# A change to a kernel

A Trainium2 kernel in raw Bass. Each change is traced through the code before it is run; then its result is given, and at the end why.

## The inputs

The reference program's inputs, by name, type and shape:

~~~text
x: float32 [4, 1024, 256]
cond_1024: float32 [4, 256]
ctx_1024: float32 [4, 64, 256]
L0_xcond_w_ada: float32 [256, 2304]
L0_xcond_b_ada: float32 [2304]
L0_xcond_w_qkv: float32 [256, 768]
L0_xcond_b_qkv: float32 [768]
L0_xcond_w_so: float32 [256, 256]
L0_xcond_b_so: float32 [256]
L0_xcond_w_q: float32 [256, 256]
L0_xcond_b_q: float32 [256]
L0_xcond_w_kv: float32 [256, 512]
L0_xcond_b_kv: float32 [512]
L0_xcond_w_co: float32 [256, 256]
L0_xcond_b_co: float32 [256]
L0_xcond_w_m1: float32 [256, 2048]
L0_xcond_b_m1: float32 [2048]
L0_xcond_w_m2: float32 [1024, 256]
L0_xcond_b_m2: float32 [256]
L1_xcond_Wq: float32 [256, 256]
L1_xcond_bq: float32 [256]
L1_xcond_Wkv: float32 [256, 512]
L1_xcond_bkv: float32 [512]
L1_xcond_Wp: float32 [256, 256]
L1_xcond_bp: float32 [256]
L1_xcond_Wss_q: float32 [256, 512]
L1_xcond_bss_q: float32 [512]
L1_xcond_Wss_kv: float32 [256, 512]
L1_xcond_bss_kv: float32 [512]
~~~

## The kernel

This version passes the check below. Parts that the changes do not touch are left out, as marked.

~~~python
from contextlib import ExitStack
import concourse.bass as bass
from concourse import mybir
F32 = mybir.dt.float32
F32R = mybir.dt.float32r
BF16 = mybir.dt.bfloat16
ALU = mybir.AluOpType
ACT = mybir.ActivationFunctionType
AX_X = mybir.AxisListType.X
P = 128
B, L, C = 4, 1024, 256
LC = 64
H, D = 16, 16
SHIFT = 64
HID = 1024
TOPK = 16
KC = C // P
HPC = P // D
PAIRS = H // 2
W = 4
BT = W * P
BLKS = L // BT
J = HID // P
# ... lines 24 to 26 left out
MSA, MCA, MLP, XQ, XKV = range(5)
NMOD = 5
CB = {}
_at = 0
for _name, _n in (("shift", NMOD * KC), ("scale", NMOD * KC), ("qk", 2 * KC), ("q2", KC), ("k0", KC),
                  ("m1", 2 * J), ("q3", KC), ("k1", KC)):
    CB[_name] = _at
    _at += _n
# ... lines 35 to 45 stand in the diff
            yield ("kT", a, c)
        for u in range(B // 2):
            yield ("vc", a, u)
def in_loop():
    def transposed(n, b):
        for c in range(KC):
            yield ("T", n, b, c)
    def qk_in(b):
# ... lines 54 to 143 left out
NB = 8
# ... lines 145 to 147 left out
PRE = list(before_loop())
# ... lines 149 to 152 left out
PLACE = {key: (n % NB, n // NB) for n, key in enumerate(PRE)}
# ... lines 154 to 157 left out
class Chain:
    def __init__(self, eng, sem):
        self.eng, self.sem, self.n = eng, sem, 0
    def step(self, instruction):
        self.n += 1
        instruction.then_inc(self.sem, 1)
    def wait(self):
        self.eng.wait_ge(self.sem, self.n)
# ... lines 166 to 169 left out
def build(nc, t_in, out):
    ctx = ExitStack()
    with ctx:
        def sb(name, shape, dt=F32):
            return ctx.enter_context(nc.sbuf_tensor(name, shape, dt))
        def sem(name):
            return ctx.enter_context(nc.semaphore(name))
        gate_d = nc.dram_tensor("gate_rows", [B, 3 * C], F32, kind="Internal").ap()
        kbd_d = nc.dram_tensor("keys_by_head", [2, B, P, KC * HPC * LC], F32, kind="Internal").ap()
        vbd_d = nc.dram_tensor("values_by_pair", [2, B, P, C], F32, kind="Internal").ap()
# ... lines 180 to 186 left out
        w_m2 = sb("w_m2", [P, J, C])
        chan = sb("chan", [P, NCB])
        rows = sb("rows", [P, 5, C])
        gate = sb("gate", [P, 3, C])
        gated_bias = sb("gated_bias", [P, 3, C])
        mod = sb("mod", [P, 2, NMOD, KC, B])
        cur = sb("cur", [P, 2, NMOD, KC])
        cur_msa = sb("cur_msa", [P, 2, KC])
# ... lines 195 to 200 stand in the diff
        minus_half = sb("minus_half", [P, W])
        xin = sb("xin", [P, W, C])
        x = sb("x", [P, BLKS, W, C])
        xh = sb("xh", [P, W, C])
        hT = sb("hT", [P, KC, BT])
        qk = sb("qk", [P, 2 * KC, BT])
        qr = sb("qr", [P, KC, BT], F32R)
        q_by_head = sb("q_by_head", [P, 2, HPC, KC, P])
# ... lines 209 to 211 left out
        oT = sb("oT", [P, KC, BT])
        stats = sb("stats", [P, W, 6])
        mv = sb("mv", [P, W, 2])
        veps = sb("veps", [P, W])
        rstd = sb("rstd", [P, W])
        negm = sb("negm", [P, W, H])
        mst = sb("mst", [P, W, P], BF16)
        mTs = sb("mTs", [P, BT], BF16)
        rden = sb("rden", [P, 2, BT])
# ... lines 221 to 224 left out
        kbd1r = sb("kbd1r", [P, KC, HPC * LC], F32R)
# ... lines 226 to 228 left out
        pT_self = pT.rearrange("p (n h q) -> p n h q", n=2, h=H)
        pT_cross = pT.rearrange("p (h q) -> p h q", h=PAIRS)
        S = arena[:, 4096:8192].rearrange("p (t n) -> p t n", t=W)
        hid = arena[:, 8192:12288].rearrange("p (j n) -> p j n", j=J)
        kT = hid[:, 0:KC, :]
        sa = rden
        q2T = hT
        def input_of(n, b):
            return qk[:, KC:, :] if (n, b) == (1, 1) else hT
        at = [0]
        def early(n):
            at[0] += n
            return arena[:, at[0] - n:at[0]]
        w_ada = early(KC * 9 * C).rearrange("p (k n) -> p k n", k=KC)
        w_ss = [early(KC * 2 * C).rearrange("p (k n) -> p k n", k=KC) for _ in range(2)]
        w_kv = [early(KC * 2 * C).rearrange("p (k n) -> p k n", k=KC) for _ in range(2)]
# ... lines 245 to 265 stand in the diff
        s_silu_c = sem("condition_silu_done")
        s_mod = sem("modulations_done")
        s_gate = sem("gate_rows_done")
        s_src2 = sem("context_doubled")
        s_keys = sem("early_keys_done")
        s_keys_stored = sem("early_keys_stored")
        s_vals = sem("early_values_done")
        s_gate_stored = sem("gate_rows_stored")
        s_zero = sem("head_blocks_zeroed")
        s_const_ready = sem("constants_rounded")
        s_half = sem("exponent_set")
        s_xin = sem("x_loaded")
# ... lines 278 to 284 left out
        s_rstd = sem("rstd_done")
# ... lines 286 to 298 left out
        s_store = [sem("stored0"), sem("stored1")]
        s_held = {nc.vector: sem("vector_held"), nc.gpsimd: sem("gpsimd_held")}
        s_dve, s_act, s_pool = sem("vector_step"), sem("scalar_step"), sem("gpsimd_step")
        def hold(eng):
            eng.sem_inc(s_held[eng], 1)
        def ps(key):
            return bank[PLACE[key][0]][:]
        def fill_wait(pe, key, it):
            b, n = PLACE[key]
            if n:
                pe.wait_ge(drained[b], it * ROUNDS[b] + n)
        def filled_wait(eng, key, it, ago=0):
            b, n = PLACE[key]
            eng.wait_ge(filled[b], it * ROUNDS[b] + (n + 1 - ago * ROUNDS[b]))
        def drained_wait(eng, key, it, ago=0):
            b, n = PLACE[key]
            eng.wait_ge(drained[b], it * ROUNDS[b] + (n + 1 - ago * ROUNDS[b]))
        def fill(ins, key):
            ins.then_inc(filled[PLACE[key][0]], 1)
        def drain(ins, key):
            ins.then_inc(drained[PLACE[key][0]], 1)
# ... lines 320 to 324 left out
            return it * NLN + (LN[n, b] + 3)
        def tiles_no(n, b, it, t, ago=0):
            return it * (NLN * W) + ((LN[n, b] - ago * NLN) * W + B // 2 + W + t + 1)
        MOD_OF = {1: MSA, 2: MCA, 3: MLP, 4: XQ}
        TILES = BLKS * W
        block = ctx.enter_context(nc.Block())
        @block.sync
        def _(sp):
# ... lines 333 to 349 stand in the diff
            sp.wait_ge(s_gate, 2)
            sp.dma_start(gate_d, gate_out).then_inc(s_gate_stored, 16)
            for a in range(2):
                for b in range(B):
                    sp.wait_ge(s_keys, a * B + b + 1)
                    sp.dma_start(kbd_d[a, b].rearrange("p (c n) -> p c n", c=KC), keys_out[b]).then_inc(s_keys_stored, 16)
            sp.wait_ge(s_gate_stored, 16)
            sp.wait_ge(s_keys_stored, 2 * B * 16)
# ... lines 358 to 366 stand in the diff
                        filled_wait(sp, ("B", b, w - 2, 3), it)
                    elif w == 0:
                        drained_wait(sp, ("qk", b, KC - 1), it, 0 if b else 1)
                    for h in range(HPC):
                        r = slice(h * D, (h + 1) * D)
                        sp.dma_start(q_by_head[r, w % 2, h, :, :], qk[r, 0:KC, w * P:(w + 1) * P]).then_inc(s_qbh[w % 2], 16)
                def load(dst, src, done):
                    sp.dma_start(dst, src).then_inc(done, 16)
                def of_batch(a):
                    return a[bass.ds(it, 1)].rearrange("a p n -> (a p) n")
                load_q(0, 0)
                load_q(0, 1)
                filled_wait(sp, ("y", 4, 1, 1), it, 1)
                load(gate[:].rearrange("p g n -> p (g n)"), gate_d[bass.ds(it, 1), :].to_broadcast([P, 3 * C]), s_g)
                load(w_so[:], wv("w_so"), s_wso)
                load(kbd[:].rearrange("p c n -> p (c n)"), of_batch(kbd_d[0]), s_kv0)
                load(vbd0[:].rearrange("p c n -> p (c n)"), of_batch(vbd_d[0]), s_kv0)
                load_q(0, 2)
                sp.wait_ge(s_xb, it * NLN + BIAS[1, 0] + 2)
                load(xin[:, 0:W - 1, :], x_d[bass.ds(it * L + BT + SHIFT, BT - P), :].rearrange("(t p) n -> p t n", p=P), s_xin)
                load(xin[0:P - SHIFT, W - 1, :], x_d[bass.ds(it * L + L - P + SHIFT, P - SHIFT), :], s_xin)
                load(xin[P - SHIFT:P, W - 1, :], x_d[bass.ds(it * L, SHIFT), :], s_xin)
                load_q(0, 3)
                load(w_co[:], wv("w_co"), s_wco)
                load_q(1, 0)
                load_q(1, 1)
                load(w_m2[:], wv("w_m2"), s_wm2)
                load_q(1, 2)
                load_q(1, 3)
                if more:
                    sp.wait_ge(s_xb, it * NLN + BIAS[1, 1] + 2)
                    load_x_first(it * L + L)
# ... lines 399 to 405 stand in the diff
            sp.wait_ge(s_store[0], (B + 1) * 16)
            sp.wait_ge(s_store[1], (3 * B + 1) * 16)
        @block.gpsimd
        def _(pool):
            own = Chain(pool, s_pool)
            def rstd_of(n, eps):
                hold(pool)
                own.step(nc.gpsimd.tensor_scalar(veps[:, 0:n], mv[:, 0:n, 1], eps, 0.0, ALU.add, ALU.add))
                own.wait()
                nc.gpsimd.tensor_tensor(rstd[:, 0:n], veps[:, 0:n], minus_half[:, 0:n], ALU.pow).then_inc(s_rstd, 1)
            own.step(nc.gpsimd.memset(minus_half[:], -0.5))
            own.wait()
            nc.gpsimd.memset(q_by_head[:, 0], 0.0).then_inc(s_zero, 1)
# ... lines 419 to 427 stand in the diff
            def keys_by_head(b, w, it, ago=0):
                if w >= 2:
                    filled_wait(pool, ("A", b, w - 2, 3), it)
                else:
                    drained_wait(pool, ("qk", b, 2 * KC - 1), it, ago)
                for c in range(KC):
                    i = nc.gpsimd.tensor_tensor(k_by_head[:, w % 2, c], kT[:, c, w * P:(w + 1) * P].unsqueeze(1).to_broadcast([P, HPC, P]),
                                                head_mask[:].unsqueeze(2).to_broadcast([P, HPC, P]), ALU.mult)
                i.then_inc(s_kbh, 1)
            def one_pass(it, more):
                def add_bias(n, b):
                    pool.wait_ge(s_xh, tiles_no(n, b, it, W - 1, 1 if (n, b) == (1, 0) else 0))
                    src = x[:, b]
                    if n == 1:
                        src = xin[:]
                        pool.wait_ge(s_store[b], it * (48 if b else 16) + 16)
                    row = rows[:, 1, :] if n == 4 else gated_bias[:, n - 1, :]
                    nc.gpsimd.tensor_tensor(x[:, b], src, row.unsqueeze(1).to_broadcast([P, W, C]), ALU.add).then_inc(s_xb, 1)
# ... lines 446 to 451 left out
                def subtract_max(b, t):
# ... lines 453 to 455 left out
                    nc.gpsimd.tensor_tensor(eS[:], S[:, t, :].rearrange("p (h n) -> p h n", h=H),
                                            top[:, :, 0:1].to_broadcast([P, H, LC]), ALU.subtract).then_inc(s_dif, 1)
                keys_by_head(0, 2, it)
                pool.wait_ge(s_g, it * 16 + 16)
                nc.gpsimd.tensor_tensor(gated_bias[:], gate[:], rows[:, 2:5, :], ALU.mult).then_inc(s_gated, 1)
# ... lines 461 to 481 left out
                for t in range(W):
                    subtract_max(1, t)
                    if t == 0:
                        pool.wait_ge(s_kv1, it * 32 + 32)
                        hold(pool)
                        nc.gpsimd.tensor_scalar(kbd1r[:], kbd[:], 1.0, 0.0, ALU.mult, ALU.add).then_inc(s_kr, 1)
# ... lines 488 to 495 left out
                drained_wait(pool, ("y", 4, 0, 1), it)
                pool.dma_start(out[bass.ds(it * L + SHIFT, BT), :].rearrange("(t p) n -> p t n", p=P), x[:, 0]).then_inc(s_store[0], 16)
                if more:
                    keys_by_head(0, 1, it)
                drained_wait(pool, ("y", 4, 1, 1), it)
                pool.dma_start(out[bass.ds(it * L + BT + SHIFT, BT - P), :].rearrange("(t p) n -> p t n", p=P),
                               x[:, 1, 0:W - 1, :]).then_inc(s_store[1], 16)
                pool.dma_start(out[bass.ds(it * L + L - P + SHIFT, P - SHIFT), :], x[0:P - SHIFT, 1, W - 1, :]).then_inc(s_store[1], 16)
# ... lines 504 to 509 stand in the diff
                one_pass(it, True)
            one_pass(B - 1, False)
# ... lines 512 to 518 stand in the diff
                    act.wait_ge(s_mod, 2)
                    for c in range(KC):
                        filled_wait(act, ("Tc", c), 0)
                        for b in range(B):
                            r = slice(b * LC, (b + 1) * LC)
                            i = nc.scalar.activation(modT[:, c, r], ps(("Tc", c))[:, r], ACT.Identity,
                                                     bias=mod[:, 0, XKV, c, b:b + 1], scale=mod[:, 1, XKV, c, b:b + 1])
                        drain(i, ("Tc", c))
                    act.wait_ge(s_keys, B)
                for c in range(KC):
                    filled_wait(act, ("kT", a, c), 0)
                    n = CB["k0" if a == 0 else "k1"] + c
                    drain(nc.scalar.activation(keysT[:, c, :], ps(("kT", a, c))[:, 0:B * LC], ACT.Identity,
                                               bias=chan[:, n:n + 1]), ("kT", a, c))
            nc.scalar.preload_act_table_set("natural_log_exp_and_others")
            def modulated(n, b, it):
                table = cur_msa if n == 1 else cur[:, :, MOD_OF[n]]
                for c in range(KC):
                    filled_wait(act, ("T", n, b, c), it)
                    drain(nc.scalar.activation(input_of(n, b)[:, c, :], ps(("T", n, b, c)), ACT.Identity,
                                               bias=table[:, 0, c:c + 1], scale=table[:, 1, c:c + 1]), ("T", n, b, c))
            def biased(dst, key, n, it):
                filled_wait(act, key, it)
                drain(nc.scalar.activation(dst, ps(key), ACT.Identity, bias=chan[:, n:n + 1]), key)
            def both(dst, rounded, key, n, it):
                filled_wait(act, key, it)
                nc.scalar.activation(rounded, ps(key), ACT.Identity, bias=chan[:, n:n + 1])
                drain(nc.scalar.activation(dst, ps(key), ACT.Identity, bias=chan[:, n:n + 1]), key)
# ... lines 547 to 555 left out
            def one_pass(it, more):
                def project_q2(b):
                    filled_wait(act, ("q2", b, KC - 1), it)
                    for c in range(KC):
                        biased(q2T[:, c, :], ("q2", b, c), CB["q2"] + c, it)
                def self_denominator(b, w):
                    filled_wait(act, ("PV", b, w), it)
                    if w >= 2:
                        drained_wait(act, ("PV", b, w - 2), it)
                    r = rden[:, w % 2, 0:KC * P]
                    own.step(nc.scalar.activation(r, ps(("PV", b, w))[:, KC * P:], ACT.Ln))
                    own.wait()
                    nc.scalar.activation(r, r, ACT.Exp, scale=-1.0).then_inc(s_rd1, 1)
                def window(b, w):
                    key = ("mT", b, w)
                    filled_wait(act, key, it)
                    drain(nc.scalar.activation(mTs[:, w * P:(w + 1) * P], ps(key)[:, 0:P // 2].bitcast(BF16), ACT.Copy), key)
                    for g in range(4):
                        key = ("B", b, w, g)
                        filled_wait(act, key, it)
# ... lines 576 to 582 left out
                def take_scores(b):
                    for t in range(W):
                        for c in range(KC):
                            key = ("S", b, t, c)
                            filled_wait(act, key, it)
                            drain(nc.scalar.activation(S[:, t, c * BT:(c + 1) * BT], ps(key), ACT.Copy), key)
                def take_probs(b, tiles):
                    for t in tiles:
                        for c in range(KC):
                            key = ("TP", b, t, c)
                            filled_wait(act, key, it)
                            drain(nc.scalar.activation(pT_cross[:, 4 * c:4 * c + 4, t * P:(t + 1) * P],
                                                       ps(key).rearrange("p (h q) -> p h q", h=4), ACT.Copy), key)
                def cross_denominator(n, b):
                    for c in range(KC):
                        key = ("D", n, b, c)
                        filled_wait(act, key, it)
                        drain(nc.scalar.activation(rden[:, c, :], ps(key), ACT.Ln), key)
                        drained_wait(act, key, it)
                        nc.scalar.activation(rden[:, c, :], rden[:, c, :], ACT.Exp, scale=-1.0).then_inc(s_rd, 1)
                def silu(b, j):
                    if j >= 2:
                        drained_wait(act, ("ub", b, j - 2), it)
                    key = ("ua", b, j)
                    filled_wait(act, key, it)
                    drain(nc.scalar.activation(sa[:, j % 2, :], ps(key), ACT.Silu, bias=chan[:, CB["m1"] + j:CB["m1"] + j + 1]), key)
# ... lines 609 to 612 left out
                def last_scores(b):
                    key = ("mT3", b)
                    filled_wait(act, key, it)
                    drain(nc.scalar.activation(mTs[:], ps(key)[:, 0:BT // 2].bitcast(BF16), ACT.Copy), key)
                    for p in range(PAIRS):
                        key = ("B3", b, p)
                        filled_wait(act, key, it)
# ... lines 620 to 657 left out
                modulated(3, 1, it)
                for j in range(J):
                    silu(1, j)
                nc.scalar.preload_act_table_set("natural_log_exp_and_others")
                cross_denominator(4, 0)
                last_in(1)
                if more:
                    next_first(it)
                last_scores(1)
                cross_denominator(4, 1)
                own.restart()
            next_first(-1)
            with act.Fori(0, B - 1) as it:
                one_pass(it, True)
            one_pass(B - 1, False)
        @block.vector
        def _(dve):
            own = Chain(dve, s_dve)
            def moments_of(src, tiles):
                for t in tiles:
                    i = nc.vector.bn_stats(stats[:, t, :], src[:, t, :])
                own.step(i)
            def moments_done(n):
                own.wait()
                for t in range(n):
                    i = nc.vector.bn_aggr(mv[:, t, :], stats[:, t, :])
                i.then_inc(s_mv, 1)
# ... lines 685 to 733 stand in the diff
                for b in range(B):
                    for c in range(KC):
                        i = nc.vector.tensor_tensor(
                            keys_out[b][:, c, :].rearrange("p (h n) -> p h n", h=HPC),
# ... lines 738 to 743 stand in the diff
                    v = v_out[:, a, 2 * u:2 * u + 2, :]
                    drain(nc.vector.tensor_tensor(v, ps(key).rearrange("p (b n) -> p b n", b=2),
                                                  vrow[a].unsqueeze(1).to_broadcast([P, 2, C]), ALU.add), key)
                    drained_wait(dve, key, 0)
# ... lines 748 to 754 stand in the diff
                    key = ("y", n, b, u)
                    filled_wait(dve, key, it)
                    v = x[:, b, 2 * u:2 * u + 2, :]
                    drain(nc.vector.tensor_tensor(v, ps(key).rearrange("p (t n) -> p t n", t=2), v, ALU.add), key)
                    if after:
                        drained_wait(dve, key, it)
                        after(u)
            def layer_norm(n, b, it):
                if n == 1:
                    src = xin[:]
                    dve.wait_ge(s_xin, it * 64 + 64 + (0 if b else 16))
                    moments(src, W)
                else:
                    src = x[:, b]
                    residual(n - 1, b, it, lambda u: moments_of(src, range(2 * u, 2 * u + 2)))
                    moments_done(W)
                normalise_for(n, b, it)
            def normalise_for(n, b, it):
                src = xin[:] if n == 1 else x[:, b]
# ... lines 774 to 780 stand in the diff
                    filled_wait(dve, key, it)
                    for i in range(2):
                        dst = vpad[:, 2 * u + i].rearrange("p h (s n) -> p h s n", n=D)[:, :, 0:4:3, :]
                        ins = nc.vector.tensor_tensor(
                            dst, ps(key)[:, i * C:(i + 1) * C].rearrange("p (h s n) -> p h s n", s=2, n=D),
                            rows[:, 0, :].rearrange("p (h s n) -> p h s n", s=2, n=D), ALU.add)
                    drain(ins, key)
            def first_keys_by_head(b, it):
                for c in range(KC):
                    drained_wait(dve, ("qk", b, KC + c), it)
                    i = nc.vector.tensor_tensor(k_by_head[:, 0, c], kT[:, c, 0:P].unsqueeze(1).to_broadcast([P, HPC, P]),
                                                head_mask[:].unsqueeze(2).to_broadcast([P, HPC, P]), ALU.mult)
                i.then_inc(s_kbh0, 1)
            def msa_modulations(batch):
                nc.vector.tensor_copy(cur_msa[:].unsqueeze(3), mod[:, :, MSA, :, bass.ds(batch, 1)]).then_inc(s_cur_msa, 1)
            def one_pass(it, more):
                def split_max(slot, done):
                    own.step(nc.vector.tensor_copy(mst[:, slot, 0:H], negm[:, slot]))
                    own.wait()
                    nc.vector.tensor_tensor(mst[:, slot, H:2 * H], negm[:, slot], mst[:, slot, 0:H], ALU.subtract).then_inc(done, 1)
                def window_max(b, w):
                    for g in range(4):
                        key = ("A", b, w, g)
                        filled_wait(dve, key, it)
                        drain(nc.vector.tensor_reduce(negm[:, w, 4 * g:4 * g + 4], ps(key).rearrange("p (h n) -> p h n", h=4),
                                                      AX_X, ALU.max, negate=True), key)
                    drained_wait(dve, ("A", b, w, 3), it)
# ... lines 808 to 813 left out
                def cross_divide(n, b):
                    for c in range(KC):
                        key = ("O", n, b, c)
                        filled_wait(dve, key, it)
                        dve.wait_ge(s_rd, (it * 4 + {(2, 0): 0, (2, 1): 1, (4, 0): 2, (4, 1): 3}[n, b]) * KC + c + 1)
                        drain(nc.vector.tensor_tensor(oT[:, c, :], ps(key), rden[:, c, :], ALU.mult), key)
                def topk_step(b, t, s):
                    Sh = S[:, t, :].rearrange("p (h n) -> p h n", h=H)
                    if s == 0:
                        drained_wait(dve, ("S", b, t, KC - 1), it)
                    elif s == 1:
                        dve.wait_ge(s_top8, it * TILES + b * W + t + 1)
                    if s:
                        own.wait()
# ... lines 828 to 832 left out
                    for h in range(H):
                        eight = top[:, h, 0:8] if s < 2 else top[:, h, 8:16]
                        src = Sh[:, h, :] if s < 2 else left[:, h, :]
# ... lines 836 to 843 left out
                def gated_linear(b, j):
                    drained_wait(dve, ("ua", b, j), it)
                    key = ("ub", b, j)
                    filled_wait(dve, key, it)
                    n = CB["m1"] + J + j
                    drain(nc.vector.scalar_tensor_tensor(hid[:, j, :], ps(key), chan[:, n:n + 1], sa[:, j % 2, :],
                                                         ALU.add, ALU.mult), key)
                def last_max(b):
                    for t in range(W):
                        for c in range(KC):
                            key = ("A3", b, t, c)
                            filled_wait(dve, key, it)
                            drain(nc.vector.tensor_reduce(negm[:, t, HPC * c:HPC * (c + 1)], ps(key).rearrange("p (h n) -> p h n", h=HPC),
                                                          AX_X, ALU.max, negate=True), key)
                        drained_wait(dve, ("A3", b, t, KC - 1), it)
                        split_max(t, s_mst3)
                nc.vector.tensor_copy(cur[:].rearrange("p s m c -> p (s m c)").unsqueeze(2),
                                      mod[:].rearrange("p s m c b -> p (s m c) b")[:, :, bass.ds(it, 1)]).then_inc(s_cur, 1)
# ... lines 862 to 911 left out
                layer_norm(4, 1, it)
                cross_divide(4, 0)
                if more:
                    msa_modulations(it + 1)
                    layer_norm(1, 0, it)
                residual(4, 0, it)
                last_max(1)
                if more:
                    first_keys_by_head(0, it)
                cross_divide(4, 1)
                if more:
# ... lines 923 to 930 stand in the diff
            with dve.Fori(0, B - 1) as it:
                one_pass(it, True)
            one_pass(B - 1, False)
        @block.tensor
        def _(pe):
            def mm(dst, lhsT, rhs, start, stop):
                return nc.tensor.matmul(dst, lhsT, rhs, start=start, stop=stop)
            def layer_inputs(n, b, outputs, it):
                for first in range(0, len(outputs), 2):
                    for k in range(KC):
                        if first == 0:
                            drained_wait(pe, ("T", n, b, k), it)
                        for key, w, at in outputs[first:first + 2]:
                            if k == 0:
                                fill_wait(pe, key, it)
                            i = mm(ps(key), w[:, k, at:at + P], input_of(n, b)[:, k, :], k == 0, k == KC - 1)
                            if k == KC - 1:
                                fill(i, key)
            def channels(key, dst, weights, rhs, it):
                fill_wait(pe, key, it)
# ... lines 951 to 984 stand in the diff
                src = (srcT, modT)[a]
                for c in range(KC):
                    key = ("kT", a, c)
                    fill(channels(key, ps(key)[:, 0:B * LC], lambda k: w_kv[a][:, k, c * P:(c + 1) * P],
                                  lambda k: src[:, k, :], 0), key)
                pe.wait_ge(s_src2, a + 1)
                for u in range(B // 2):
                    key = ("vc", a, u)
                    for i_ in range(2):
                        i = channels(key, ps(key)[:, i_ * C:(i_ + 1) * C],
                                     lambda k: src2[:, k, 2 * u + i_].rearrange("p d n -> p (d n)"),
                                     lambda k: w_kv[a][:, k, C:2 * C], 0)
                    fill(i, key)
            pe.wait_ge(s_weights, 5 * 16)
            def transposed(n, b, it):
                for c in range(KC):
                    key = ("T", n, b, c)
                    fill_wait(pe, key, it)
# ... lines 1003 to 1018 left out
            def one_pass(it, more):
                def scores_for_max(b, w):
# ... lines 1021 to 1024 left out
                    for g in range(4):
                        key = ("A", b, w, g)
                        fill_wait(pe, key, it)
                        c, h = g // 2, (g % 2) * 4
                        fill(mm(ps(key), qr[:, c, w * P:(w + 1) * P], k_by_head[:, w % 2, c, h:h + 4, :], True, True), key)
                def scores_minus_max(b, w):
                    key = ("mT", b, w)
                    fill_wait(pe, key, it)
# ... lines 1033 to 1035 left out
                    for g in range(4):
                        key = ("B", b, w, g)
                        fill_wait(pe, key, it)
                        c, h = g // 2, (g % 2) * 4
                        mm(ps(key), kT[:, c, w * P:(w + 1) * P], q_by_head[:, w % 2, h:h + 4, c, :], True, False)
                        if g == 0:
                            drained_wait(pe, ("mT", b, w), it)
# ... lines 1043 to 1046 left out
                def window_values(b, w):
                    key = ("PV", b, w)
                    fill_wait(pe, key, it)
                    drained_wait(pe, ("B", b, w, 3), it)
# ... lines 1051 to 1060 left out
                def project(n, b):
                    w, src, chunks = {1: (w_so, oT, KC), 2: (w_co, oT, KC), 3: (w_m2, hid, J), 4: (w_p, oT, KC)}[n]
                    if n <= 3:
                        pe.wait_ge(s_gated, it * 4 + n + 1)
                    if n == 1:
                        drained_wait(pe, ("PV", b, W - 1), it)
                    elif n == 3:
                        drained_wait(pe, ("ub", b, J - 1), it)
                    else:
                        drained_wait(pe, ("O", n, b, KC - 1), it)
                    for u in range(2):
                        key = ("y", n, b, u)
                        fill_wait(pe, key, it)
# ... lines 1074 to 1079 left out
                def windows(b):
                    drained_wait(pe, ("v", b, 1), it, 0 if b else 1)
# ... lines 1082 to 1093 left out
                def scores(b, tiles):
                    if b == 0:
                        pe.wait_ge(s_kv0, it * 32 + 32)
                    drained_wait(pe, ("q2", b, KC - 1), it)
                    for t in tiles:
                        for c in range(KC):
                            key = ("S", b, t, c)
                            fill_wait(pe, key, it)
                            fill(mm(ps(key), q2T[:, c, t * P:(t + 1) * P], kbd[:, c, :], True, True), key)
                def values(n, b):
                    vals = vbd0 if n == 2 else vbd1
                    drained_wait(pe, ("TP", b, W - 1, KC - 1) if n == 2 else ("B3", b, PAIRS - 1), it)
                    for c in range(KC):
                        key = ("D", n, b, c)
                        fill_wait(pe, key, it)
# ... lines 1109 to 1112 left out
                        fill_wait(pe, key, it)
# ... lines 1114 to 1116 left out
                def probs(b, tiles):
                    for t in tiles:
                        pe.wait_ge(s_prob, it * TILES + b * W + t + 2)
                        for c in range(KC):
                            key = ("TP", b, t, c)
                            fill_wait(pe, key, it)
                            for p in range(4):
                                at = (4 * c + p) * P
# ... lines 1125 to 1133 left out
                def last_for_max(b):
                    pe.wait_ge(s_kr, it + 1)
                    drained_wait(pe, ("q3", b, KC - 1), it)
                    for t in range(W):
                        for c in range(KC):
                            key = ("A3", b, t, c)
                            fill_wait(pe, key, it)
                            fill(mm(ps(key), qr[:, c, t * P:(t + 1) * P], kbd1r[:, c, :], True, True), key)
                def last_scores(b):
                    def pair_rows(p):
                        at = 2 * p * P + P - LC
                        return head_rows[:].rearrange("p h n -> p (h n)")[:, at:at + 2 * LC]
                    def products(p):
                        key = ("B3", b, p)
                        fill_wait(pe, key, it)
# ... lines 1149 to 1155 left out
                    fill_wait(pe, key, it)
# ... lines 1157 to 1160 left out
                    drained_wait(pe, key, it)
# ... lines 1162 to 1206 left out
            def pass_over(key, it):
                fill_wait(pe, key, it)
                pe.sem_inc(filled[PLACE[key][0]], 1)
                pe.sem_inc(drained[PLACE[key][0]], 1)
# ... lines 1211 to 1222 left out
def kernel(**inputs):
    import numpy as np
    import concourse.bacc as bacc
    from concourse.bass_utils import run_bass_kernel_spmd
    def arr(name):
        return np.ascontiguousarray(inputs[name])
    def cols(v):
        return v.reshape(-1, P).T
    a, b = "L0_xcond_", "L1_xcond_"
    ada = arr(a + "b_ada").reshape(3, 3, C)
    ssq, sskv = arr(b + "bss_q").reshape(2, C), arr(b + "bss_kv").reshape(2, C)
    bqkv, bkv, bkv1 = arr(a + "b_qkv"), arr(a + "b_kv"), arr(b + "bkv")
    chan = np.concatenate([
        cols(np.concatenate([ada[0, 0], ada[1, 0], ada[2, 0], ssq[1], sskv[1]])),
        cols(np.concatenate([ada[0, 1], ada[1, 1], ada[2, 1], ssq[0], sskv[0]])),
        cols(bqkv[:2 * C]), cols(arr(a + "b_q")), cols(bkv[:C]), cols(arr(a + "b_m1")), cols(arr(b + "bq")), cols(bkv1[:C])], axis=1)
    rows = np.concatenate([bqkv[2 * C:], arr(b + "bp"), arr(a + "b_so"), arr(a + "b_co"), arr(a + "b_m2"), bkv[C:], bkv1[C:]])[None, :]
# ... lines 1240 to 1247 stand in the diff
        "ctxT": ctx.T.reshape(KC, P, B * LC).transpose(1, 0, 2),
# ... lines 1249 to 1255 stand in the diff
    }
    for n in ("w_ada", "w_qkv", "w_so", "w_q", "w_kv", "w_co", "w_m1", "w_m2"):
        arrays[n] = arr(a + n)
    for n in ("Wq", "Wkv", "Wp", "Wss_q", "Wss_kv"):
        arrays[n] = arr(b + n)
    arrays = {"in_" + k: np.ascontiguousarray(v) for k, v in arrays.items()}
    nc = bacc.Bacc("TRN2", target_bir_lowering=False, num_devices=1)
    t_in = {k[3:]: nc.dram_tensor(k, v.shape, mybir.dt.from_np(v.dtype), kind="ExternalInput").ap() for k, v in arrays.items()}
    out = nc.dram_tensor("out", [B * L, C], F32, kind="ExternalOutput").ap()
    build(nc, t_in, out)
    res = run_bass_kernel_spmd(nc, [arrays], core_ids=[0])
    return res.results[0]["out"].reshape(B, L, C)
~~~

## The check

Each version is built for the chip and then run in the instruction-level simulator with its race detector on. The run must end, and the outputs must be finite and agree with the reference within bounds. A version can fail by a data race, a semaphore race, a deadlock, NaN or inf, wrong values, a read of memory that it has not written, or a refusal by the build. The simulator fills memory that was never written with NaN and refuses most reads of bytes that still belong to an earlier tile. The race detector takes semaphore waits and drains, with what follows from them, as order. Queue order serves between TensorE's matmuls and transposes, except in the row-tile case below; on another engine it does not order a compute instruction's write after an earlier compute instruction's read, whatever the distance. It also counts as data races, when nothing orders them, two engines on one PSUM bank and 32-partition quadrant, reads included; two matmuls from different row tiles of one tiling mode into one bank and quadrant; and two Pool instructions in which different Q7 cores both read or both write the same 16 partitions, the cores being counted from each operand's start partition. A wait on an engine's compute instruction covers its earlier compute instructions. Most reads of SBUF or PSUM bytes last written under another tensor's name are refused, padding included.

## Change 1, to the kernel above

~~~diff
--- before.py
+++ after.py
@@ -35,11 +35,11 @@
 NCB = _at
 ROWS = ("v_self", "p", "so", "co", "m2", "v0", "v1")
 def before_loop():
-    yield ("mod",)
-    for i in range(2):
-        yield ("gate", i)
     for a in range(2):
         if a == 1:
+            yield ("mod",)
+            for i in range(2):
+                yield ("gate", i)
             for c in range(KC):
                 yield ("Tc", c)
         for c in range(KC):
@@ -195,6 +195,7 @@
         ident = sb("ident", [P, P])
         identb = sb("identb", [P, P], BF16)
         head_rows = sb("head_rows", [P, H, P], BF16)
+        head_select = sb("head_select", [P, H])
         head_mask = sb("head_mask", [P, HPC])
         pair_mask = sb("pair_mask", [P, 2 * D])
         ones_half = sb("ones_half", [P, 2, 2 * D])
@@ -245,21 +246,22 @@
         v_out = early(2 * B * C).rearrange("p (a b n) -> p a b n", a=2, b=B)
         src2 = early(KC * B * 2 * LC).rearrange("p (k b d n) -> p k b d n", k=KC, b=B, d=2)
         keysT = early(KC * B * LC).rearrange("p (k n) -> p k n", k=KC)
-        srcT = hT[:, 0, :].rearrange("p (k n) -> p k n", k=KC)
-        modT = hT[:, 1, :].rearrange("p (k n) -> p k n", k=KC)
+        x1 = x[:, 1].rearrange("p t n -> p (t n)").rearrange("p (a k n) -> p a k n", a=2, k=KC)
+        srcT = x1[:, 0]
+        modT = x1[:, 1]
         x_keys = x[:, 0].rearrange("p t n -> p (t n)").rearrange("p (c n) -> p c n", c=KC)
         keys_out = [kbd[:], x_keys, left[:].rearrange("p (c h) n -> p c (h n)", c=KC),
                     eS[:].rearrange("p (c h) n -> p c (h n)", c=KC)]
-        ctx_rows = xin[:, 0:2, :]
+        ctx_rows = rden[:, 1, :].rearrange("p (t n) -> p t n", t=B // 2)
         condT = rden[:, 0, 0:KC * B].rearrange("p (k b) -> p k b", k=KC)
         scondT = rden[:, 0, 16:16 + KC * B].rearrange("p (k b) -> p k b", k=KC)
         gate_in = oT[0:B, :, :].rearrange("p k n -> p (k n)")[:, 0:3 * C]
         gate_out = qk[0:B, 0:2, :].rearrange("p k n -> p (k n)")[:, 0:3 * C]
         vrow = [qk[:, KC, 0:C], qk[:, KC, C:2 * C]]
-        head_rows_f = x[:].rearrange("p b t n -> p (b t n)")
         bank = [ctx.enter_context(nc.psum_tensor(f"bank{i}", [P, BT], F32)) for i in range(NB)]
         filled = [sem(f"filled{i}") for i in range(NB)]
         drained = [sem(f"drained{i}") for i in range(NB)]
+        s_context = sem("context_and_weights_loaded")
         s_early = sem("early_inputs_loaded")
         s_consts = sem("constants_loaded")
         s_weights = sem("weights_loaded")
@@ -333,17 +335,21 @@
             def wv(name):
                 return t_in[name].rearrange("(k p) n -> p k n", p=P)
             for dst, src in ((condT, t_in["condT"]), (srcT, t_in["ctxT"]), (ctx_rows, t_in["ctx_rows"]),
-                             (chan[:], t_in["chan"]), (gate_in, t_in["gate_bias"].to_broadcast([B, 3 * C])),
-                             (rows[:].rearrange("p r n -> p (r n)"), t_in["rows"][:, 0:5 * C].to_broadcast([P, 5 * C])),
-                             (vrow[0], t_in["rows"][:, 5 * C:6 * C].to_broadcast([P, C])),
-                             (vrow[1], t_in["rows"][:, 6 * C:7 * C].to_broadcast([P, C])),
-                             (w_ada, wv("w_ada")), (w_ss[0], wv("Wss_q")), (w_ss[1], wv("Wss_kv")),
-                             (w_kv[0], wv("w_kv")), (w_kv[1], wv("Wkv"))):
+                             (chan[:], t_in["chan"]), (w_kv[0], wv("w_kv")),
+                             (head_mask[:], t_in["head_mask"]), (pair_mask[:], t_in["pair_mask"]),
+                             (vrow[0], t_in["rows"][:, 5 * C:6 * C].to_broadcast([P, C]))):
+                sp.dma_start(dst, src).then_inc(s_context, 16)
+            x_d = t_in["x"]
+            def load_x_first(token):
+                sp.dma_start(xin[:], x_d[bass.ds(token + SHIFT, BT), :].rearrange("(t p) n -> p t n", p=P)).then_inc(s_xin, 16)
+            load_x_first(0)
+            for dst, src in ((w_ada, wv("w_ada")), (w_ss[0], wv("Wss_q")), (w_ss[1], wv("Wss_kv")),
+                             (gate_in, t_in["gate_bias"].to_broadcast([B, 3 * C])), (ident[:], t_in["ident"]),
+                             (w_kv[1], wv("Wkv")), (vrow[1], t_in["rows"][:, 6 * C:7 * C].to_broadcast([P, C]))):
                 sp.dma_start(dst, src).then_inc(s_early, 16)
-            for dst, src in ((ident[:], t_in["ident"]), (head_rows_f, t_in["head_rows"]),
-                             (head_mask[:], t_in["head_mask"]),
-                             (pair_mask[:], t_in["pair_mask"]),
-                             (ones_half[:].rearrange("p s n -> p (s n)"), t_in["ones_half"])):
+            for dst, src in ((head_select[:], t_in["head_select"]),
+                             (ones_half[:].rearrange("p s n -> p (s n)"), t_in["ones_half"]),
+                             (rows[:].rearrange("p r n -> p (r n)"), t_in["rows"][:, 0:5 * C].to_broadcast([P, 5 * C]))):
                 sp.dma_start(dst, src).then_inc(s_consts, 16)
             for dst, name in ((w_qkv, "w_qkv"), (w_q2, "w_q"), (w_m1, "w_m1"), (w_q3, "Wq"), (w_p, "Wp")):
                 sp.dma_start(dst[:], wv(name)).then_inc(s_weights, 16)
@@ -358,9 +364,6 @@
             sp.wait_ge(s_store[0], 16)
             sp.wait_ge(s_store[1], 16)
             sp.wait_ge(s_zero, 2)
-            x_d = t_in["x"]
-            def load_x_first(token):
-                sp.dma_start(xin[:], x_d[bass.ds(token + SHIFT, BT), :].rearrange("(t p) n -> p t n", p=P)).then_inc(s_xin, 16)
             def one_pass(it, more):
                 def load_q(b, w):
                     if w >= 2:
@@ -399,7 +402,6 @@
                 filled_wait(sp, ("S", 1, W - 1, KC - 1), it)
                 load(kbd[:].rearrange("p c n -> p (c n)"), of_batch(kbd_d[1]), s_kv1)
                 load(vbd1[:].rearrange("p c n -> p (c n)"), of_batch(vbd_d[1]), s_kv1)
-            load_x_first(0)
             with sp.Fori(0, B - 1) as it:
                 one_pass(it, True)
             one_pass(B - 1, False)
@@ -419,9 +421,6 @@
             pool.sem_inc(s_xb, 1)
             pool.wait_ge(s_mv, 1)
             rstd_of(B // 2, EPS1)
-            for a in range(2):
-                pool.wait_ge(s_vals, 2 * (a + 1))
-                pool.dma_start(vbd_d[a].rearrange("b p n -> p b n"), v_out[:, a]).then_inc(s_store[a], 16)
             def rstd_step(n, b, it):
                 pool.wait_ge(s_mv, moments_no(n, b, it))
                 rstd_of(W, EPS1 if n == 4 else EPS0)
@@ -504,6 +503,9 @@
                 pool.dma_start(out[bass.ds(it * L, SHIFT), :], x[P - SHIFT:P, 1, W - 1, :]).then_inc(s_store[1], 16)
                 own.restart()
             rstd_step(1, 0, -1)
+            for a in range(2):
+                pool.wait_ge(s_vals, 2 * (a + 1))
+                pool.dma_start(vbd_d[a].rearrange("b p n -> p b n"), v_out[:, a]).then_inc(s_store[a], 16)
             keys_by_head(0, 1, -1)
             own.restart()
             with pool.Fori(0, B - 1) as it:
@@ -512,7 +514,7 @@
         @block.scalar
         def _(act):
             own = Chain(act, s_act)
-            act.wait_ge(s_early, 13 * 16)
+            act.wait_ge(s_context, 8 * 16)
             nc.scalar.activation(scondT, condT, ACT.Silu).then_inc(s_silu_c, 1)
             for a in range(2):
                 if a == 1:
@@ -685,49 +687,23 @@
             def moments(src, n):
                 moments_of(src, range(n))
                 moments_done(n)
-            def normalise(src, n):
+            def normalise(dst, src, n):
                 for t in range(n):
-                    nc.vector.tensor_scalar(xh[:, t, :], src[:, t, :], mv[:, t, 0:1], rstd[:, t:t + 1],
+                    nc.vector.tensor_scalar(dst[:, t, :], src[:, t, :], mv[:, t, 0:1], rstd[:, t:t + 1],
                                             ALU.subtract, ALU.mult).then_inc(s_xh, 1)
             dve.sem_inc(s_prob, 1)
             nc.vector.memset(vpad[:], 0.0)
             nc.vector.memset(mst[:], 0.0)
-            dve.wait_ge(s_early, 13 * 16)
+            nc.vector.memset(q_by_head[:, 1], 0.0).then_inc(s_zero, 1)
+            dve.wait_ge(s_context, 8 * 16)
             moments(ctx_rows, B // 2)
             def double_context(src):
                 for k in range(KC):
                     i = nc.vector.tensor_copy(src2[:, k], src[:, k, :].rearrange("p (b n) -> p b n", b=B)
                                               .unsqueeze(2).to_broadcast([P, B, 2, LC]))
                 i.then_inc(s_src2, 1)
-            double_context(srcT)
-            dve.wait_ge(s_rstd, 1)
-            normalise(ctx_rows, B // 2)
-            dve.wait_ge(s_consts, 5 * 16)
-            nc.vector.tensor_copy(identb[:], ident[:])
-            nc.vector.tensor_copy(head_rows[:].rearrange("p h n -> p (h n)"), head_rows_f).then_inc(s_const_ready, 1)
-            filled_wait(dve, ("mod",), 0)
-            half = NMOD * KC
-            for s in range(2):
-                bias = chan[:, s * half:(s + 1) * half].unsqueeze(2).to_broadcast([P, half, B])
-                i = nc.vector.scalar_tensor_tensor(
-                    mod[:, s].rearrange("p m c b -> p (m c) b"),
-                    ps(("mod",))[:, s * half * B:(s + 1) * half * B].rearrange("p (m b) -> p m b", b=B),
-                    float(s), bias, ALU.add, ALU.add)
-                i.then_inc(s_mod, 1)
-            dve.wait_ge(s_mod, 2)
-            dve.sem_inc(drained[PLACE[("mod",)][0]], 1)
-            for i in range(2):
-                filled_wait(dve, ("gate", i), 0)
-                n = (2 - i) * C
-                own.step(nc.vector.tensor_tensor(gate_out[:, i * 2 * C:i * 2 * C + n], ps(("gate", i))[0:B, 0:n],
-                                                 gate_in[:, i * 2 * C:i * 2 * C + n], ALU.add))
-                own.wait()
-                dve.sem_inc(drained[PLACE[("gate", i)][0]], 1)
-                dve.sem_inc(s_gate, 1)
-            for a in range(2):
-                if a == 1:
-                    drained_wait(dve, ("Tc", 1), 0)
-                    double_context(modT)
+            def early_keys(a):
+                if a:
                     dve.wait_ge(s_keys_stored, B * 16)
                 for c in range(KC):
                     drained_wait(dve, ("kT", a, c), 0)
@@ -738,6 +714,7 @@
                             keysT[:, c, b * LC:(b + 1) * LC].unsqueeze(1).to_broadcast([P, HPC, LC]),
                             head_mask[:].unsqueeze(2).to_broadcast([P, HPC, LC]), ALU.mult)
                     i.then_inc(s_keys, 1)
+            def early_values(a):
                 for u in range(B // 2):
                     key = ("vc", a, u)
                     filled_wait(dve, key, 0)
@@ -748,7 +725,26 @@
                     v = v.rearrange("p b (h n) -> p (b h) n", n=2 * D)
                     nc.vector.tensor_tensor(v, v, pair_mask[:].unsqueeze(1).to_broadcast([P, 2 * PAIRS, 2 * D]),
                                             ALU.mult).then_inc(s_vals, 1)
-            nc.vector.memset(q_by_head[:, 1], 0.0).then_inc(s_zero, 1)
+            def modulations_and_gates():
+                filled_wait(dve, ("mod",), 0)
+                half = NMOD * KC
+                for s in range(2):
+                    bias = chan[:, s * half:(s + 1) * half].unsqueeze(2).to_broadcast([P, half, B])
+                    i = nc.vector.scalar_tensor_tensor(
+                        mod[:, s].rearrange("p m c b -> p (m c) b"),
+                        ps(("mod",))[:, s * half * B:(s + 1) * half * B].rearrange("p (m b) -> p m b", b=B),
+                        float(s), bias, ALU.add, ALU.add)
+                    i.then_inc(s_mod, 1)
+                dve.wait_ge(s_mod, 2)
+                dve.sem_inc(drained[PLACE[("mod",)][0]], 1)
+                for i in range(2):
+                    filled_wait(dve, ("gate", i), 0)
+                    n = (2 - i) * C
+                    own.step(nc.vector.tensor_tensor(gate_out[:, i * 2 * C:i * 2 * C + n], ps(("gate", i))[0:B, 0:n],
+                                                     gate_in[:, i * 2 * C:i * 2 * C + n], ALU.add))
+                    own.wait()
+                    dve.sem_inc(drained[PLACE[("gate", i)][0]], 1)
+                    dve.sem_inc(s_gate, 1)
             def residual(n, b, it, after=None):
                 dve.wait_ge(s_xb, it * NLN + BIAS[n, b] + 2)
                 for u in range(2):
@@ -774,7 +770,7 @@
                 dve.wait_ge(s_rstd, moments_no(n, b, it))
                 if LN[n, b]:
                     filled_wait(dve, ("T", *ORDER[LN[n, b] - 1], 1), it)
-                normalise(src, W)
+                normalise(xh, src, W)
             def take_values(b, it):
                 for u in range(2):
                     key = ("v", b, u)
@@ -923,8 +919,22 @@
                     take_values(0, it)
                 residual(4, 1, it)
                 own.restart()
+            double_context(srcT)
+            dve.wait_ge(s_rstd, 1)
+            normalise(ctx_rows, ctx_rows, B // 2)
+            layer_norm(1, 0, -1)
+            early_values(0)
+            early_keys(0)
+            dve.wait_ge(s_early, 7 * 16)
+            nc.vector.tensor_copy(identb[:], ident[:])
+            dve.wait_ge(s_consts, 3 * 16)
+            nc.vector.tensor_copy(head_rows[:], head_select[:].unsqueeze(2).to_broadcast([P, H, P])).then_inc(s_const_ready, 1)
+            modulations_and_gates()
             msa_modulations(0)
-            layer_norm(1, 0, -1)
+            drained_wait(dve, ("Tc", 1), 0)
+            double_context(modT)
+            early_values(1)
+            early_keys(1)
             first_keys_by_head(0, -1)
             take_values(0, -1)
             own.restart()
@@ -951,34 +961,37 @@
                 for k in range(KC):
                     i = mm(dst, weights(k), rhs(k), k == 0, k == KC - 1)
                 return i
-            pe.wait_ge(s_early, 13 * 16)
-            pe.wait_ge(s_silu_c, 1)
-            for s in range(2):
-                for m in range(NMOD):
-                    for c in range(KC):
-                        if m <= MLP:
-                            w, col = w_ada, (3 * m + s) * C + c * P
-                        else:
-                            w, col = w_ss[m - XQ], (1 - s) * C + c * P
-                        at = ((s * NMOD + m) * KC + c) * B
-                        for k in range(KC):
-                            i = mm(ps(("mod",))[:, at:at + B], w[:, k, col:col + P], scondT[:, k, :], k == 0, k == KC - 1)
-            fill(i, ("mod",))
-            for i_ in range(2):
-                for m in ((MSA, MCA), (MLP,))[i_]:
-                    at = (m - 2 * i_) * C
-                    for k in range(KC):
-                        i = mm(ps(("gate", i_))[0:B, at:at + C], scondT[:, k, :], w_ada[:, k, (3 * m + 2) * C:(3 * m + 3) * C],
-                               k == 0, k == KC - 1)
-                fill(i, ("gate", i_))
+            pe.wait_ge(s_context, 8 * 16)
             for a in range(2):
                 if a == 1:
+                    pe.wait_ge(s_early, 7 * 16)
+                    pe.wait_ge(s_silu_c, 1)
+                    fill_wait(pe, ("mod",), 0)
+                    for s in range(2):
+                        for m in range(NMOD):
+                            for c in range(KC):
+                                if m <= MLP:
+                                    w, col = w_ada, (3 * m + s) * C + c * P
+                                else:
+                                    w, col = w_ss[m - XQ], (1 - s) * C + c * P
+                                at = ((s * NMOD + m) * KC + c) * B
+                                for k in range(KC):
+                                    i = mm(ps(("mod",))[:, at:at + B], w[:, k, col:col + P], scondT[:, k, :], k == 0, k == KC - 1)
+                    fill(i, ("mod",))
+                    for i_ in range(2):
+                        fill_wait(pe, ("gate", i_), 0)
+                        for m in ((MSA, MCA), (MLP,))[i_]:
+                            at = (m - 2 * i_) * C
+                            for k in range(KC):
+                                i = mm(ps(("gate", i_))[0:B, at:at + C], scondT[:, k, :], w_ada[:, k, (3 * m + 2) * C:(3 * m + 3) * C],
+                                       k == 0, k == KC - 1)
+                        fill(i, ("gate", i_))
                     pe.wait_ge(s_xh, B // 2)
                     pe.wait_ge(s_const_ready, 1)
                     for c in range(KC):
                         fill_wait(pe, ("Tc", c), 0)
                         for t in range(B // 2):
-                            i = nc.tensor.transpose(ps(("Tc", c))[:, t * P:(t + 1) * P], xh[:, t, c * P:(c + 1) * P], ident[:])
+                            i = nc.tensor.transpose(ps(("Tc", c))[:, t * P:(t + 1) * P], ctx_rows[:, t, c * P:(c + 1) * P], ident[:])
                         fill(i, ("Tc", c))
                     for c in range(KC):
                         drained_wait(pe, ("Tc", c), 0)
@@ -1240,8 +1253,8 @@
     ctx = arr("ctx_1024").reshape(B * LC, C)
     r, one = np.arange(P), np.float32(1)
     head = np.arange(H)
-    head_rows = np.zeros((P, H, P), np.float32)
-    head_rows[:2 * H] = ((r[:2 * H] % H)[:, None] == head[None, :])[:, :, None]
+    head_select = np.zeros((P, H), np.float32)
+    head_select[:2 * H] = (r[:2 * H] % H)[:, None] == head[None, :]
     arrays = {
         "x": arr("x").reshape(B * L, C),
         "condT": arr("cond_1024").T.reshape(KC, P, B).transpose(1, 0, 2),
@@ -1249,7 +1262,7 @@
         "ctx_rows": ctx.reshape(B // 2, P, C).transpose(1, 0, 2),
         "chan": chan, "gate_bias": ada[:, 2].reshape(1, 3 * C), "rows": rows,
         "ident": np.eye(P, dtype=np.float32),
-        "head_rows": head_rows.reshape(P, H * P),
+        "head_select": head_select,
         "head_mask": (r[:, None] // D == np.arange(HPC)[None, :]).astype(np.float32),
         "pair_mask": (r[:, None] // LC == np.arange(2 * D)[None, :] // D).astype(np.float32),
         "ones_half": np.repeat(np.eye(2, dtype=np.float32), D, axis=1).reshape(1, 4 * D).repeat(P, axis=0),
~~~

### Trace

1. The diff, in order.
 - `before_loop`: `mod` and both `gate` keys move after group a=0, so `PLACE` banks change.
 - New `head_select` [P,16] (64 bytes a partition). `head_rows_f` over `x` is removed.
 - `srcT`/`modT` move from `hT` to `x[:,1]`, and `ctx_rows` from `xin` to `rden[:,1]`.
 - SP: loads are split over `s_context`, `s_early` and `s_consts`. The first x load comes earlier.
 - Pool: the value stores move after `rstd_step(1,0,-1)`.
 - ACT: the first wait becomes `s_context`.
 - DVE: `normalise` gets `dst`, and the prologue is reordered with `layer_norm(1,0,-1)` early.
 - PE: the a=0 keys and values come before `mod` and the gates, and the transposes read `ctx_rows`.
 - Host: `head_select` replaces `head_rows`.

2. DMA counts. `s_context` has condT, srcT, ctx_rows, chan, w_kv[0], head_mask, pair_mask and vrow[0]: 8, waited as `8 * 16`. `s_early` has w_ada, two w_ss, gate_in, ident, w_kv[1] and vrow[1]: 7. `s_consts` has 3. Every wait is for the full total, which is what the Trainium skill (DMA: Bandwidth & Descriptors) requires before data counts as landed. `s_xin` reaches 16 first, and the wait at it=-1, b=0 is -64+64+16 = 16.

3. Banks in the new order: kT00 0, kT01 1, vc00 2, vc01 3, mod 4, gate0 5, gate1 6, Tc0 7. The second round has Tc1 0, kT10 1, kT11 2, vc10 3, vc11 4. Second-round fills need kT00 (ACT), kT01 (ACT), vc00 (DVE), vc01 (DVE) and mod (DVE) drained. All five drains precede the corresponding need: DVE runs `early_values(0)` and `modulations_and_gates()` before it waits for Tc1. The count is still 13, so later placement does not shift by length.

4. Do shapes fit? `x[:,1]` has 4·256 = 1024 elements, and a·k·n = 2·2·256 = 1024. `rden[:,1,:]` has 512 = 2·256. condT and scondT lie in `rden[:,0,0:24]`, disjoint. `head_select[:].unsqueeze(2)` broadcasts [P,16] to [P,16,128], a legal VectorE cast from SBUF to BF16 with the same values as before.

5. Can the prologue cycle? PE fills kT0, needs `s_src2` 1 (DVE, right after context moments), then fills vc0. DVE drains vc0; ACT drains kT0; DVE makes keys 0 with `s_keys` at 4. PE fills mod after `s_early` and `s_silu_c`, then the gates, on fresh banks. DVE gives `s_const_ready` before reading mod, so Tc is not blocked by it. ACT waits `s_mod` 2, drains Tc, then waits `s_keys` 4, already reachable. That part closes.

6. SP waits `s_gate` 2 before it stores any key. `early_keys(1)` waits `s_keys_stored` at 64. DVE has produced both gates by then, so SP can store the four a=0 blocks; a=1 stores need `s_keys` at 5, so they cannot fill that count. It closes.

7. Early `layer_norm(1,0,-1)`: are `stats` and `mv` overwritten under readers? The first `bn_aggr` reads `stats`; DVE then waits `s_rstd` 1, which Pool gives after `s_mv` 1, so the new `bn_stats` is ordered. `normalise(ctx_rows, ctx_rows, ...)` reads `mv` and `rstd`. The new `bn_aggr` follows `own.wait()` on the last `bn_stats`, and that covers the earlier normalise. Pool's second `rstd_of` waits for `s_mv` 2, hence after both the normalise and the first pow. `veps`, `mv` and `rstd` are ordered.

8. In-place normalise: the read by `bn_stats` is closed by `own.wait()`. Input and output coincide exactly; the hazard named by the Trainium skill (VectorE: DVE Perf Modes) is partial overlap. PE reads `ctx_rows` after `pe.wait_ge(s_xh, B // 2)`, the first two increments, both from the context. The four later ones write `xh`, which the Tc transposes no longer read.

9. `layer_norm(1,0,-1)` has one more wait: `filled_wait(dve, ("T", *ORDER[LN[n, b] - 1], 1), it)`. Could its value at it=-1 need a fill beyond gate1? If so DVE would stop before `s_const_ready`, on which PE's Tc depends. The value is `it * ROUNDS[b] + n + 1`, and the loop keys' `PLACE`, `ROUNDS` and `ORDER` are in lines left out. Fills 0 to 6 are available at that point; Tc0 and later are not. The printed lines show no such requirement, but they do not exclude it. This stays the one open risk.

10. Reuse of `x`. `x[:,0]` still serves key block 1. `x[:,1]` is next written by `add_bias(1,1)`, which waits `s_store[1]` 16; that store follows `s_vals` 4 and thus the vc1 fills, later on PE than every read of `modT` or `srcT`. DVE's doubling reads precede its value products. Ordered. `add_bias(1,0)` needs `gated_bias`, hence `s_g`, whose load SP issues after `sp.wait_ge(s_keys_stored, 2 * B * 16)`.

11. Reuse of `rden`. ACT's first denominator follows a wait on a PV fill, after PE's reads of scondT and `ctx_rows`. `src2` is rewritten for a=1 after DVE's `filled_wait` on vc01, so PE's a=0 reads are finished. `keysT` is rewritten after `act.wait_ge(s_keys, B)`.

12. Who covers late constants? DVE waits for `s_consts`, so `rows[:,0]` is safe in `take_values`. Pool reads `rows` after a filled wait on `("A",0,0,3)` in `keys_by_head(0, 2, it)`; PE had waited `s_const_ready`, which follows DVE's `s_consts`. `ones_half` is covered for PE likewise. `head_mask` and `pair_mask` are in `s_context`, waited by DVE; Pool reaches `head_mask` through the drained qk.

13. Pool's value stores after `rstd_step(1,0,-1)`: that step needs `s_mv` 2, which DVE gives before any value work, and SP's `s_store` waits come after the keys. No cycle. `gate_out` in `qk` is stored by SP before the passes; whether ACT's first write to `qk` waits for `s_gate_stored` is in lines left out, and the gate store now starts later than before. This is a second, smaller risk.

14. Weighing. Counts, banks, buffer moves and the moments chain close. The riskiest visible new access is the second `bn_aggr` into `mv`, closed by `own.wait()` in `moments_done`. What remains is the unseen placement behind step 9, which would show as a deadlock, and the unseen guard of step 13. No printed line leads to a failure, so the forecast is a pass.

Verdict before the run: it passes the check (chance of passing: 66 in 100).

### Result

The version failed with a data race.

~~~text
RaceCondition: Single-core race (core 0)
WRITE(qk) without proper synchronization with prior op READ(qk) that updates gate_rows_stored to 16, but this WRITE only waited on gate_rows_stored >= 0. The prior op is SDMA packets on HWDGE queue of SP (qSPDynamicHW) engines 0,1,2,3 (#24 on engine 0).
Prior Instruction I-77 :  SP DMACopy wait:S[gate_rows_done]>=2 out=[dt.float32@gate_rows_set:[[768, 4], [1, 768]]] in=[dt.float32@qk_set:[[2048, 4], [1, 768]]] queue=qSPDynamicHW mode=Copy oob_is_err=True cce_op=AluOpType.bypass single_packet=False ant_dge_precooked=True  update:S[gate_rows_stored]+=16
Current Instruction I-744 : ACT Activation out=[dt.float32@qk_set:[[2048, 128], [1, 512]]] in=[dt.float32@bank1_set:[[512, 128], [1, 512]], dt.float32@chan_set+20:[[48, 128], [1, 1]], 1, 0] func=ActivationFunctionType.Identity  update:S[drained1]++1
~~~

## Trying a fix

Step 13 found it: I-77 stores gate_rows from qk, and ACT's I-744 writes qk with gate_rows_stored >= 0. The early s_xin load lost that cover. ACT needs s_gate_stored, plus the same cover for v_out beneath kT (s_store[0]) and, only as a precaution, a wait on s_vals for vrow[1] in qk.

~~~diff
--- before.py
+++ after.py
@@ -669,4 +669,7 @@
                 cross_denominator(4, 1)
                 own.restart()
+            act.wait_ge(s_gate_stored, 16)
+            act.wait_ge(s_store[0], 16)
+            act.wait_ge(s_vals, 4)
             next_first(-1)
             with act.Fori(0, B - 1) as it:
~~~

The waits precede ACT's likely first writes of qk and kT. The arena sums put kT at 8192 to 9216 and v_out from 8704, so the value store was exposed too. No cycle is visible: ACT has drained both Tc and all kT keys, and SP, Pool and DVE then need nothing further from it. The remaining risk is another consumer in left-out lines that relied on the late x load. A pass is likely. Chance of passing: 82 in 100.

The patched version passed the check.

The run confirms that the patched version passes. It was not run on a chip. The three waits were tested together, so the need for `s_store[0]` is reasoned, not proven by the run, and `s_vals` is only a precaution. The patch cures the fault and keeps the early load. It gives up some overlap: ACT's first pass inputs now wait for stores and values. Returning `load_x_first(0)` alone behind SP's waits would deadlock: DVE's early `layer_norm(1, 0, -1)` waits for `s_xin` before DVE makes the gates that SP waits for. That layer norm would have to move back behind the value and key work too, which gives up the hoist (not run). The body of `next_first` is left out, so it is inferred that ACT's first writes of `qk` and `kT` in the passes stand behind the three waits.

## Why change 1 failed

The deciding rule comes from the message: a wait must order the write after the DMA's read. The Trainium skill (DMA: Bandwidth & Descriptors) agrees that only the full 16 shows completion. Before the change the chain was gate stored → x load → layer norm → PE → ACT.

A chip could be harmed: the store is queued behind five weight loads, and PE's `s_weights` wait does not cover it, so the stored gate rows could receive projected values (not run).

The trace in hindsight. Step 13 looked for a direct ACT wait: "whether ACT's first write to `qk` waits for `s_gate_stored` is in lines left out". The printed guard was the position of `load_x_first(0)`, which the diff removes from behind SP's waits. Step 14 then went wrong in saying that "No printed line leads to a failure" and that the buffer moves close: the diff itself shows that load moving, with no printed wait that replaces the order. Step 2 checked only the counts.

No step visited `v_out` against `kT`. The early buffers before it sum to 4608 + 2·1024 + 2·1024 = 8704, so `v_out` is 8704 to 10752, while `kT` is 8192 to 9216. SP's waits on `s_store` also protected that overlap while the x load stood behind them. They remain, but no longer order ACT, so ACT's keys could overwrite values still being stored (a second race, not shown by a run). The patched version closes it with ACT's wait on `s_store[0]`.

Step 9's risk did not occur: ACT reached a `qk` write, which needs that layer norm.

To carry over. When a load is hoisted above a queue's waits, list every buffer those waits protected through the load's completion semaphore, overlays in a shared arena included, and check that each later overwrite is still ordered another way, or give it a new order.
